# Gated linear attention with carried state, then ternary squared-ReLU feed-forward

A Trainium2 kernel in raw Bass, and a series of changes to it. Each change is traced through the code, then its result is given.

The kernel walks 8 batches of 1024 tokens in units of 256 tokens, two 128-token chunks each, and every engine runs its own unrolled first batch, a `Fori` over the middle batches and an unrolled last batch. A setup phase loads the weights, scales them, makes the feed-forward matrices ternary and prepares the first unit. In each `slot` the tensor engine computes scores, values and state for the current unit, the feed-forward for the previous one and projections or transposes for the next two, while the scalar and vector engines evacuate banks and, with the Pool engine, do the elementwise work. Most working buffers have two halves chosen by `u % 2`, and setup scratch is laid over buffers that only the steady state uses. All order between engines comes from counting semaphores, such as `setup_v`, `ffn_fill`, `ffn_h_done` and `front_full`, awaited at computed values.

## The inputs

The reference program's inputs, by name, type and shape:

~~~text
L0_attn_x: float32 [8, 1024, 256]
L0_attn_Wq: float32 [256, 256]
L0_attn_Wk: float32 [256, 256]
L0_attn_Wv: float32 [256, 256]
L0_attn_Wo: float32 [256, 256]
L0_attn_gw: float32 [1, 16]
L0_attn_sw: float32 [1, 16]
L0_ffn_fast_b: float32 [16, 16]
L0_ffn_w_fc: float32 [1024, 256]
L0_ffn_w_proj: float32 [256, 1024]
L0_ffn_u: float32 [1024, 16]
L0_ffn_v: float32 [16, 256]
L0_ffn_gate: float32 []
~~~

## The kernel

This version passes the check below. Parts that the changes do not touch are left out, as marked.

~~~python
from contextlib import ExitStack
import numpy as np
import concourse.bass as bass
from concourse import mybir
F32 = mybir.dt.float32
F32R = mybir.dt.float32r
F16 = mybir.dt.float16
I32 = mybir.dt.int32
ALU = mybir.AluOpType
ACT = mybir.ActivationFunctionType
AX = mybir.AxisListType
P = 128
B, L, D = 8, 1024, 256
H, HD = 16, 16
HID = 1024
RANK = 16
KT = D // P
HT = HID // P
UNIT = 256
CH = UNIT // P
NU = L // UNIT
PAIRS = H // 2
VG = D + 2 * H
WTOK = 2 * D + VG
EPS = 1e-5
(XT, QK0, VG0, QK1, VG1, KS0, QS0, CUM, QT, KS1, QS1, GCT) = range(12)
FILLS = 12
FRONT_A = (XT, VG0, VG1, CUM, QS0, QS1)
def unit_after(b, u, k):
    return b + (u + k) // NU, (u + k) % NU
def exists(b):
    return not isinstance(b, int) or 0 <= b < B
def upto(b, u, per_unit, k):
    return (b * NU + u) * per_unit + k + 1
def started(value):
    return not isinstance(value, int) or value > 0
def gated_attention_ternary_ffn(nc, x, w_qk, w_qkv_t, wo_t, gates, low_rank, w_fc, w_proj, shapes, out):
    x_v = x.rearrange("b l d -> (b l) d").rearrange("(t c p) d -> t p c d", c=CH, p=P)
    out_v = out.rearrange("b l d -> (b l) d").rearrange("(t c p) d -> t p c d", c=CH, p=P)
    with ExitStack() as ctx:
        def sb(name, shape, dt=F32):
            return ctx.enter_context(nc.sbuf_tensor(name, shape, dt))
        def psum(name):
            return ctx.enter_context(nc.psum_tensor(name, [P, 512], F32))
        def sem(name):
            return ctx.enter_context(nc.semaphore(name))
# ... lines 47 to 50 left out
        head_of_sb = shapes_sb[:, 3 * P:].rearrange("p (t h) -> p t h", t=KT)
        ident16 = sb("ident16", [P, P], F16)
        ones = sb("ones", [P, P])
        w_stage = sb("w_stage", [P, KT, WTOK])
# ... lines 55 to 60 left out
        wfc_l = sb("wfc_l", [P, KT, HID], F32R)
        wproj_t = sb("wproj_t", [P, HT, D], F32R)
        proj_scale = sb("proj_scale", [P, D])
        unscale = sb("unscale", [P, H])
# ... lines 65 to 67 left out
        head_un = sb("head_un", [P, KT])
        gates_sb = sb("gates_sb", [P, 2, KT])
        gw_col, sw_col = gates_sb[:, 0], gates_sb[:, 1]
        sw_diag = sb("sw_diag", [P, KT, H])
        low_rank_sb = sb("low_rank_sb", [RANK, RANK + D + HID + 1])
# ... lines 73 to 76 left out
        fbv = sb("fbv", [RANK, D])
        fc_scale = sb("fc_scale", [P, 3, HT])
        pj_scale = sb("pj_scale", [P, 3, KT])
        inv_proj = sb("inv_proj", [P, D])
# ... lines 81 to 93 left out
        vg = sb("vg", [P, 2, CH, VG])
        parts = sb("parts", [P, CH, 2 * H, 4, HD], F16)
        k_stack = sb("k_stack", [P, 2, CH, PAIRS, P], F16)
        q_diag = sb("q_diag", [P, 2, CH, PAIRS, 2, P], F16)
        q_t = sb("q_t", [P, 2, CH, KT, P])
        exp_neg = sb("exp_neg", [P, CH, 2 * H])
# ... lines 100 to 110 left out
        decay_t = sb("decay_t", [P, 2, CH, KT, P])
        v_pad = sb("v_pad", [P, 2, CH, H, 2 * HD])
        masked = sb("masked", [P, 4, 512])
        state = sb("state", [P, KT, P])
        state_diag = sb("state_diag", [P, KT, P])
        attn = sb("attn", [P, CH, KT, P])
        attn_h = sb("attn_h", [P, 2, CH, KT, P], F32R)
        attn_l = sb("attn_l", [P, 2, CH, KT, P], F32R)
        relu_sq = sb("relu_sq", [P, 4, 512])
        relu, sq = relu_sq[:, 0:2], relu_sq[:, 2:4]
        sq_h = sb("sq_h", [P, 4, 512], F32R)
        sq_l = sb("sq_l", [P, 4, 512], F32R)
        y_both = sb("y_both", [P, 4, CH, D])
        y_scaled, y_out = y_both[:, 0:2], y_both[:, 2:4]
        fc_nat = relu_sq[:].rearrange("p g n -> p (g n)").rearrange("p (t n) -> p t n", t=HT)
        pj_nat = masked[:].rearrange("p g n -> p (g n)").rearrange("p (t n) -> p t n", t=KT)
        qk_nat = y_both[:, 0:2]
        spare_a, spare_b = (y_both[:, g:g + 2].rearrange("p g c n -> p (g c n)").bitcast(F16) for g in (0, 2))
        fc_below, fc_abs = (s.rearrange("p (t n) -> p t n", t=HT) for s in (spare_a, spare_b))
        pj_below = spare_b.rearrange("p (t n) -> p t n", t=KT)
        fc_diag = qk[:, 1].rearrange("p c n -> p (c n)").rearrange("p (t n) -> p t n", t=HT)
        front_a = psum("front_a")
        front_b = psum("front_b")
        score_bank = [psum("score_a"), psum("score_b")]
        attn_bank = psum("attn_bank")
        hid_bank = [psum("hid_a"), psum("hid_b")]
        y_bank = psum("y_bank")
        x_loaded = [sem(f"x_loaded{i}") for i in range(NU)]
        heads_loaded = sem("heads_loaded")
        tokens_w_loaded = sem("tokens_w_loaded")
        fc_loaded = sem("fc_loaded")
        proj_loaded = sem("proj_loaded")
        wo_loaded = sem("wo_loaded")
        zeroed = sem("zeroed")
        setup_v = sem("setup_v")
        setup_pe = sem("setup_pe")
        abs_sums_done = sem("abs_sums_done")
        fc_diag_done = sem("fc_diag_done")
        below_done = sem("below_done")
        wtok_h_done = sem("wtok_h_done")
        ffn_fill = sem("ffn_fill")
        ffn_h_done = sem("ffn_h_done")
        stats_done = sem("stats_done")
        moments_done = sem("moments_done")
# ... lines 155 to 185 left out
        values_done = sem("values_done")
        attn_full = sem("attn_full")
        attn_done = sem("attn_done")
        state_done = sem("state_done")
        state_diag_done = sem("state_diag_done")
        attn_h_done = sem("attn_h_done")
        attn_l_done = sem("attn_l_done")
        hid_full = sem("hid_full")
        relu_done = sem("relu_done")
        sq_done = sem("sq_done")
        sq_h_done = sem("sq_h_done")
        sq_l_done = sem("sq_l_done")
        proj_done = sem("proj_done")
        y_full = sem("y_full")
        y_scaled_done = sem("y_scaled_done")
        y_out_done = sem("y_out_done")
        stored = [sem("stored_even"), sem("stored_odd")]
        V_ROW_MAX, V_HEAD_SCALES, V_SW_DIAG, V_W_STAGE, V_SMALL_READ, V_FC_SCALES, V_PJ_SCALES, V_WTOK, V_FC_TERNARY = (
            1, 5, 6, 7, 10, 12, 14, 16, 17)
        V_PJ_TERNARY, V_FC_LOW, V_DONE = 18, 22, 27
        PE_HEAD_SUM, PE_SMALL = 1, 2
        fc_banks = [hid_bank[0], hid_bank[1], y_bank, attn_bank]
        proj_banks = [*score_bank, *hid_bank]
        def heads_bc(ap, n):
            return ap.unsqueeze(len(ap.shape)).to_broadcast([*ap.shape, n])
        def v_heads(par, c, first, count):
            flat = v_pad[:, par, c].rearrange("p h x -> p (h x)")[:, first * 2 * HD:(first + count) * 2 * HD]
            return flat.rearrange("p (g s e) -> p g s e", s=4, e=HD)[:, :, 0:4:3, :]
        block = ctx.enter_context(nc.Block())
        @block.sync
        def _(sp):
            def load(b, u):
                if not exists(b):
                    return
                if started(upto(b, u, 1, 0) - NU):
                    sp.wait_ge(y_out_done, upto(b, u, 1, 0) - NU)
                sp.dma_start(x_sb[:, u], x_v[b * NU + u]).then_inc(x_loaded[u], 16)
            def store(b, u):
                if not exists(b):
                    return
                sp.wait_ge(y_out_done, upto(b, u, 1, 0))
                sp.dma_start(out_v[b * NU + u], y_out[:, u % 2]).then_inc(stored[u % 2], 16)
            def slot(b, u):
                load(*unit_after(b, u, 3))
                store(*unit_after(b, u, -1))
            load(0, 0)
            sp.dma_start(shapes_sb[:], shapes).then_inc(heads_loaded, 16)
            sp.dma_start(gates_sb[:], gates.rearrange("g p t -> p g t")).then_inc(heads_loaded, 16)
            sp.dma_start(qk_nat, w_qk.rearrange("w (t p) n -> p w t n", p=P)).then_inc(heads_loaded, 16)
            sp.dma_start(w_stage[:, :, 0:3 * D], w_qkv_t.rearrange("(t p) n -> p t n", p=P)).then_inc(tokens_w_loaded, 16)
            sp.dma_start(low_rank_sb[:], low_rank).then_inc(tokens_w_loaded, 16)
            sp.dma_start(wo_stage[:], wo_t.rearrange("(t p) n -> p t n", p=P)).then_inc(wo_loaded, 16)
            load(0, 1)
            load(0, 2)
            for u in range(NU):
                slot(0, u)
            with sp.Fori(1, B - 1) as b:
                for u in range(NU):
                    slot(b, u)
            for u in range(NU):
                slot(B - 1, u)
            slot(B, 0)
            for par in range(2):
                sp.wait_ge(stored[par], 16 * B * NU // 2)
        @block.gpsimd
        def _(pool):
# ... lines 252 to 313 left out
            def slot(b, u):
                nxt, prev, after = unit_after(b, u, 1), unit_after(b, u, -1), unit_after(b, u, 2)
                diagonal_state(b, u, 0)
                attn_parts(b, u, 0)
                waits_to_normalise(*after)
                values_and_decay(*nxt)
                normalise(*after)
                diagonal_state(b, u, 1)
                attn_parts(b, u, 1)
                residual(*prev)
# ... lines 324 to 332 left out
            nc.gpsimd.memset(q_diag[:], 0.0).then_inc(zeroed, 1)
            pool.wait_ge(setup_v, V_FC_SCALES)
            below(fc_nat, HT, fc_scale, fc_below)
            pool.wait_ge(setup_v, V_PJ_SCALES)
            below(pj_nat, KT, pj_scale, pj_below)
            pool.wait_ge(zeroed, 4)
            slot(-1, NU - 1)
# ... lines 340 to 348 left out
        def _(act):
# ... lines 350 to 352 left out
            def rstd_guess(b, u):
                if not exists(b):
                    return
                par = u % 2
                act.wait_ge(ln_ready, upto(b, u, 1, 0))
                nc.scalar.activation(log_var[:, par], var_eps[:, par], ACT.Ln).then_inc(log_var_done, 1)
                act.wait_ge(log_var_done, upto(b, u, 1, 0))
                nc.scalar.activation(guess[:, par], log_var[:, par], ACT.Exp, scale=-0.5).then_inc(guess_done, 1)
            def xt_high(b, u):
                if not exists(b):
                    return
                bank = filled(b, u, XT)
                pb, pu = unit_after(b, u, -NU)
                if exists(pb):
                    act.wait_ge(hid_full, upto(pb, pu, 4, 3))
                nc.scalar.activation(xt_h[:, u], bank[:].rearrange("p (c t n) -> p c t n", c=CH, t=KT),
                                     ACT.Copy).then_inc(xt_h_done, 1)
# ... lines 370 to 386 left out
            def gate_exp(b, u):
                if not exists(b):
                    return
                act.wait_ge(vg_done, upto(b, u, CH, CH - 1))
                pb, pu = unit_after(b, u, -1)
                if exists(pb):
                    act.wait_ge(dens_done, upto(pb, pu, 2, 1))
                nc.scalar.activation(exp_neg[:], vg[:, u % 2, :, D:VG], ACT.Exp, scale=-1.0).then_inc(exp_neg_done, 1)
            def gate_log(b, u):
                if not exists(b):
                    return
                act.wait_ge(dens_done, upto(b, u, 2, 1))
                pb, pu = unit_after(b, u, -1)
                if exists(pb):
                    act.wait_ge(front_full, upto(pb, pu, FILLS, CUM))
                    act.wait_ge(before_step, upto(pb, pu, 2, 1))
                nc.scalar.activation(log_den[:], gate_den[:], ACT.Ln).then_inc(log_den_done, 1)
            def keys_stacked(b, u, c):
                if not exists(b):
                    return
                bank = filled(b, u, [KS0, KS1][c])
                pb, pu = unit_after(b, u, -2)
                if exists(pb):
                    act.wait_ge(score_full, upto(pb, pu, 4 * CH, 4 * CH - 1))
                nc.scalar.activation(k_stack[:, u % 2, c], bank[:].bitcast(F16).rearrange("p (g n) -> p g n", g=PAIRS),
                                     ACT.Copy).then_inc(k_stack_done, 1)
            def queries_stacked(b, u, c):
                if not exists(b):
                    return
                bank = filled(b, u, [QS0, QS1][c])
                if isinstance(b, int) and b == 0 and u < 2:
                    act.wait_ge(zeroed, 4)
                for half in range(2):
                    rows = slice(64 * half, 64 * half + 64)
                    nc.scalar.activation(q_diag[rows, u % 2, c, :, half, :],
                                         bank[rows].bitcast(F16).rearrange("p (g n) -> p g n", g=PAIRS),
                                         ACT.Copy).then_inc(q_diag_done, 1)
            def query_t(b, u):
                if not exists(b):
                    return
                bank = filled(b, u, QT)
                nc.scalar.activation(q_t[:, u % 2], bank[:].rearrange("p (c t n) -> p c t n", c=CH, t=KT),
                                     ACT.Copy).then_inc(q_t_done, 1)
            def decay_exp(b, u):
                if not exists(b):
                    return
                act.wait_ge(log_c_done, upto(b, u, 1, 0))
                pb, pu = unit_after(b, u, -1)
                if exists(pb):
                    act.wait_ge(decay_out_done, upto(pb, pu, 1, 0))
                nc.scalar.activation(decay[:], log_c[:], ACT.Exp, scale=-1.0).then_inc(decay_done, 1)
            def decay_transposed(b, u):
                if not exists(b):
                    return
                bank = filled(b, u, GCT)
                pb, pu = unit_after(b, u, -2)
                if exists(pb):
                    act.wait_ge(attn_done, upto(pb, pu, CH, CH - 1))
                nc.scalar.activation(decay_t[:, u % 2], bank[:].rearrange("p (c t n) -> p c t n", c=CH, t=KT),
                                     ACT.Copy).then_inc(decay_t_done, 1)
# ... lines 447 to 456 left out
            def slot(b, u):
                nxt, prev, after = unit_after(b, u, 1), unit_after(b, u, -1), unit_after(b, u, 2)
                projected(*nxt, 0)
                squares(*prev, 0)
                projected(*nxt, 1)
                gate_exp(*nxt)
                keys_stacked(*nxt, 0)
                gate_log(*nxt)
                queries_stacked(*nxt, 0)
                squares(*prev, 1)
                squares(*prev, 2)
                rstd_guess(*after)
                decay_exp(*nxt)
                query_t(*nxt)
                squares(*prev, 3)
                keys_stacked(*nxt, 1)
                queries_stacked(*nxt, 1)
                decay_transposed(*nxt)
                xt_high(*after)
            def abs_sums(nat, tiles, scales, scratch):
                for t in range(tiles):
                    last = nc.scalar.activation(scratch[:, t], nat[:, t], ACT.Abs, accum_out=scales[:, 0, t:t + 1])
                last.then_inc(abs_sums_done, 1)
            def fc_diagonals():
                act.wait_ge(heads_loaded, 16 * 3)
                act.wait_ge(setup_v, V_FC_SCALES)
                for t in range(HT):
                    last = nc.scalar.activation(fc_diag[:, t], ident_sb, ACT.Copy, scale=fc_scale[:, 0, t:t + 1])
                last.then_inc(fc_diag_done, 1)
            def token_weights_high():
                act.wait_ge(setup_v, V_W_STAGE)
                nc.scalar.activation(wtok_h[:], w_stage[:], ACT.Copy).then_inc(wtok_h_done, 1)
            def fc_high(i):
                act.wait_ge(ffn_fill, i + 1)
                nc.scalar.activation(wfc_h[:, i // 2, 512 * (i % 2):512 * (i % 2) + 512], fc_banks[i][:],
                                     ACT.Copy).then_inc(ffn_h_done, 1)
            def proj_taken(i):
                act.wait_ge(ffn_fill, 4 + i + 1)
                nc.scalar.activation(wproj_t[:, 2 * i:2 * i + 2, :], proj_banks[i][:].rearrange("p (t n) -> p t n", t=2),
                                     ACT.Copy).then_inc(ffn_h_done, 1)
            def set_up():
                first, second = (0, 0), (0, 1)
                rstd_guess(*first)
                act.wait_ge(fc_loaded, 16)
                abs_sums(fc_nat, HT, fc_scale, fc_abs)
                act.wait_ge(proj_loaded, 16)
                act.wait_ge(abs_sums_done, 1)
                abs_sums(pj_nat, KT, pj_scale, pj_below)
                xt_high(*first)
                token_weights_high()
                fc_diagonals()
                projected(*first, 0)
                projected(*first, 1)
                gate_exp(*first)
                gate_log(*first)
                fc_high(0)
                fc_high(1)
                keys_stacked(*first, 0)
                queries_stacked(*first, 0)
                fc_high(2)
                fc_high(3)
                rstd_guess(*second)
                decay_exp(*first)
                proj_taken(0)
                query_t(*first)
                proj_taken(1)
                keys_stacked(*first, 1)
                queries_stacked(*first, 1)
                proj_taken(2)
                proj_taken(3)
                decay_transposed(*first)
                xt_high(*second)
            nc.scalar.preload_act_table_set("natural_log_exp_and_others")
            act.dma_start(fc_nat, w_fc.rearrange("(t p) n -> p t n", p=P)).then_inc(fc_loaded, 16)
            act.dma_start(pj_nat, w_proj.rearrange("(t p) n -> p t n", p=P)).then_inc(proj_loaded, 16)
            set_up()
            for u in range(NU):
                slot(0, u)
            with act.Fori(1, B - 1) as b:
                for u in range(NU):
                    slot(b, u)
            for u in range(NU):
                slot(B - 1, u)
            slot(B, 0)
        @block.vector
        def _(dve):
            steps = [0]
            def count(ins):
                steps[0] += 1
                ins.then_inc(setup_v, 1)
            def step(ins):
                count(ins)
                dve.wait_ge(setup_v, steps[0])
            def head_scales():
                step(nc.vector.tensor_reduce(row_max[:].rearrange("p w t -> p (w t)"),
                                             qk_nat.rearrange("p w t n -> p (w t) n"), AX.X, ALU.max,
                                             apply_absolute_value=True))
                assert steps[0] == V_ROW_MAX
                dve.wait_ge(setup_pe, PE_HEAD_SUM)
                pow2 = head_pow[:].rearrange("p w t -> p (w t)")
# ... lines 557 to 559 left out
                count(nc.vector.tensor_tensor(head_un[:], head_pow[:, 0], head_pow[:, 1], ALU.mult))
                assert steps[0] == V_HEAD_SCALES
                nc.vector.tensor_scalar(sw_diag[:, 0], head_of_sb[:, 0], sw_col[:, 0:1], None, ALU.mult)
                count(nc.vector.tensor_scalar(sw_diag[:, 1], head_of_sb[:, 1], sw_col[:, 1:2], None, ALU.mult))
                assert steps[0] == V_SW_DIAG
            def token_weights():
                for t in range(KT):
                    nc.vector.tensor_scalar(w_stage[:, t, 3 * D:3 * D + H], head_of_sb[:, t], gw_col[:, t:t + 1], None,
                                            ALU.mult)
                dve.wait_ge(setup_pe, PE_SMALL)
                nc.vector.tensor_copy(w_stage[:, :, 3 * D + H:WTOK],
                                      hid_bank[1][:, 0:KT * H].rearrange("p (t h) -> p t h", t=KT))
                dve.wait_ge(tokens_w_loaded, 16 * 2)
                cols = w_stage[:, :, 0:2 * D]
                count(nc.vector.tensor_tensor(cols, cols, hid_bank[0][:].unsqueeze(1).to_broadcast([P, KT, 2 * D]),
                                              ALU.mult))
                assert steps[0] == V_W_STAGE
                count(nc.vector.tensor_scalar(unscale[:], score_bank[1][:, 0:H], 1.0 / HD, None, ALU.mult))
                count(nc.vector.tensor_copy(fbv[:], score_bank[0][0:RANK, 0:D]))
                count(nc.vector.tensor_scalar(ut_sb, ut_sb, gate_sb[:, 0:1], None, ALU.mult))
                assert steps[0] == V_SMALL_READ
            def scales_of(scales, width):
                step(nc.vector.tensor_scalar(scales[:, 0], scales[:, 0], 1.0 / width, 1e-5, ALU.mult, ALU.max))
                nc.vector.tensor_scalar(scales[:, 1], scales[:, 0], 0.5, None, ALU.mult)
                count(nc.vector.tensor_scalar(scales[:, 2], scales[:, 0], -0.5, None, ALU.mult))
            def ternary(nat, tiles, scales, low):
                for t in range(tiles):
                    last = nc.vector.scalar_tensor_tensor(out=nat[:, t], in0=nat[:, t], scalar=scales[:, 1, t:t + 1],
                                                          in1=low[:, t], op0=ALU.is_gt, op1=ALU.subtract)
                count(last)
            def fc_low(i):
                cols = wfc_h[:, i // 2, 512 * (i % 2):512 * (i % 2) + 512]
                dve.wait_ge(ffn_h_done, i + 1)
                count(nc.vector.tensor_tensor(wfc_l[:, i // 2, 512 * (i % 2):512 * (i % 2) + 512], fc_banks[i][:],
                                              cols.bitcast(F32), ALU.subtract))
            def output_weights():
                dve.wait_ge(ffn_fill, 9)
                step(nc.vector.tensor_copy(proj_scale[:], y_bank[:, 0:D]))
                step(nc.vector.reciprocal(inv_proj[:], proj_scale[:]))
                dve.wait_ge(wo_loaded, 16)
                step(nc.vector.tensor_tensor(wo_stage[:], wo_stage[:], inv_proj[:].unsqueeze(1).to_broadcast([P, KT, D]),
                                             ALU.mult))
                step(nc.vector.tensor_copy(wo_h[:], wo_stage[:]))
                count(nc.vector.tensor_tensor(wo_l[:], wo_stage[:], wo_h[:].bitcast(F32), ALU.subtract))
                assert steps[0] == V_DONE
            def set_up():
                first, second = (0, 0), (0, 1)
                nc.vector.memset(before[:], 0.0)
                stats_of(*first)
                waits_for_stats(*first)
                moments_of(*first)
                scalars_of(*first)
                refine_rstd(*first)
                dve.wait_ge(heads_loaded, 16 * 3)
                nc.vector.tensor_copy(ident16[:], ident_sb)
                head_scales()
                token_weights()
                dve.wait_ge(abs_sums_done, 1)
                scales_of(fc_scale, D)
                assert steps[0] == V_FC_SCALES
                dve.wait_ge(abs_sums_done, 2)
                scales_of(pj_scale, HID)
                assert steps[0] == V_PJ_SCALES
                xt_low(*first)
                dve.wait_ge(wtok_h_done, 1)
                for t in range(KT):
                    count(nc.vector.tensor_tensor(wtok_l[:, t], w_stage[:, t], wtok_h[:, t].bitcast(F32), ALU.subtract))
                assert steps[0] == V_WTOK
                dve.wait_ge(below_done, 1)
                ternary(fc_nat, HT, fc_scale, fc_below)
                assert steps[0] == V_FC_TERNARY
                qk_parts(*first, 0)
                dve.wait_ge(below_done, 2)
                ternary(pj_nat, KT, pj_scale, pj_below)
                assert steps[0] == V_PJ_TERNARY
                dens(*first)
                qk_parts(*first, 1)
                sums_before(*first)
                stats_of(*second)
                waits_for_stats(*second)
                moments_of(*second)
                scalars_of(*second)
                fc_low(0)
                fc_low(1)
                fc_low(2)
                fc_low(3)
                clip_log(*first)
                assert steps[0] == V_FC_LOW
                refine_rstd(*second)
                decays(*first)
                output_weights()
                xt_low(*second)
            def stats_of(b, u):
                if not exists(b):
                    return
                dve.wait_ge(x_loaded[u], (b + 1) * 16)
                for c in range(CH):
                    last = nc.vector.bn_stats(stats[:, c], x_sb[:, u, c])
                last.then_inc(stats_done, 1)
            def waits_for_stats(b, u):
                if not exists(b):
                    return
                dve.wait_ge(stats_done, upto(b, u, 1, 0))
            def moments_of(b, u):
                if not exists(b):
                    return
                for c in range(CH):
                    last = nc.vector.bn_aggr(moments[:, u % 2, c], stats[:, c])
                last.then_inc(moments_done, 1)
            def scalars_of(b, u):
# ... lines 670 to 693 left out
            def xt_low(b, u):
                if not exists(b):
                    return
                dve.wait_ge(xt_h_done, upto(b, u, 1, 0))
                nc.vector.tensor_tensor(xt_l[:, u], front_a[:].rearrange("p (c t n) -> p c t n", c=CH, t=KT),
                                        xt_h[:, u].bitcast(F32), ALU.subtract).then_inc(xt_l_done, 1)
            def qk_parts(b, u, c):
                if not exists(b):
                    return
                src = qk[:, u % 2, c].rearrange("p (h e) -> p h e", e=HD)
                dve.wait_ge(part_h_done, upto(b, u, CH, c))
                nc.vector.tensor_tensor(parts[:, c, :, 2, :], src, parts[:, c, :, 0, :],
                                        ALU.subtract).then_inc(part_l_done, 1)
                dve.wait_ge(part_l_done, upto(b, u, CH, c))
                q, k = parts[:, c, 0:H], parts[:, c, H:2 * H]
                nc.vector.tensor_copy(q[:, :, 1::2, :], q[:, :, 0::2, :])
                nc.vector.tensor_copy(k[:, :, 3, :], k[:, :, 0, :])
                nc.vector.tensor_copy(k[:, :, 1, :], k[:, :, 2, :]).then_inc(parts_done, 1)
            def dens(b, u):
                if not exists(b):
                    return
                dve.wait_ge(exp_neg_done, upto(b, u, 1, 0))
                pb, pu = unit_after(b, u, -1)
                if exists(pb):
                    dve.wait_ge(log_den_done, upto(pb, pu, 1, 0))
                nc.vector.tensor_scalar(gate_den[:], exp_neg[:, :, 0:H], 1.0, 1e6, ALU.add, ALU.min).then_inc(dens_done, 1)
                nc.vector.tensor_scalar(write_den[:], exp_neg[:, :, H:2 * H], 1.0, None, ALU.add).then_inc(dens_done, 1)
            def sums_before(b, u):
                if not exists(b):
                    return
                par = u % 2
                dve.wait_ge(log_den_done, upto(b, u, 1, 0))
                if started(upto(b, u, 2, 0) - 1):
                    dve.wait_ge(before_step, upto(b, u, 2, 0) - 1)
                nc.vector.tensor_tensor(before[:, par, 1], before[:, par, 0], log_den[:, 0], ALU.add).then_inc(before_step, 1)
                dve.wait_ge(before_step, upto(b, u, 2, 0))
                if u == NU - 1:
                    nc.vector.memset(before[:, 1 - par, 0], 0.0).then_inc(before_step, 1)
                else:
                    nc.vector.tensor_tensor(before[:, 1 - par, 0], before[:, par, 1], log_den[:, 1],
                                            ALU.add).then_inc(before_step, 1)
# ... lines 735 to 812 left out
            def slot(b, u):
                nxt, prev, after = unit_after(b, u, 1), unit_after(b, u, -1), unit_after(b, u, 2)
                mask(b, u, 0, 0)
                mask(b, u, 0, 1)
                mask(b, u, 0, 2)
                mask(b, u, 0, 3)
                qk_parts(*nxt, 0)
                stats_of(*after)
                split_squares(*prev, 0)
                qk_parts(*nxt, 1)
                dens(*nxt)
                chunk_out(b, u, 0)
                waits_for_stats(*after)
                mask(b, u, 1, 0)
                moments_of(*after)
                mask(b, u, 1, 1)
                scalars_of(*after)
                sums_before(*nxt)
                split_squares(*prev, 1)
                mask(b, u, 1, 2)
                mask(b, u, 1, 3)
                clip_log(*nxt)
                split_squares(*prev, 2)
                refine_rstd(*after)
                decays(*nxt)
                chunk_out(b, u, 1)
                split_squares(*prev, 3)
                xt_low(*after)
                scale_y(*prev)
# ... lines 842 to 851 left out
        def _(pe):
            mm = nc.tensor.matmul
            def head_products():
                pe.wait_ge(heads_loaded, 16 * 3)
                pe.wait_ge(setup_v, V_ROW_MAX)
                mm(score_bank[0][:, 0:2 * KT], same_head_sb, row_max[:].rearrange("p w t -> p (w t)"),
                   start=True, stop=True).then_inc(setup_pe, 1)
                pe.wait_ge(setup_v, V_SW_DIAG)
                for i in range(2 * KT):
                    col = head_inv[:, i // KT, i % KT:i % KT + 1]
                    mm(hid_bank[0][:, i * P:i * P + P], col.to_broadcast([P, P]), ident_sb, start=True, stop=True)
                for m in range(KT):
                    for t in range(KT):
                        mm(hid_bank[1][:, m * H:m * H + H], qk_nat[:, 1, t, m * P:m * P + P], sw_diag[:, t],
                           start=(t == 0), stop=(t == KT - 1))
                for t in range(KT):
# ... lines 868 to 870 left out
                mm(score_bank[0][0:RANK, 0:D], fbt_sb, v_sb, start=True, stop=True).then_inc(setup_pe, 1)
            def fc_weights(i):
                t, g = i // 2, i % 2
                for j in range(4):
                    mm(fc_banks[i][:, j * P:j * P + P], fc_nat[:, 4 * g + j, t * P:t * P + P], fc_diag[:, 4 * g + j],
                       start=(j == 0), stop=False, skip_group_check=True)
                mm(fc_banks[i][:], fbv[:, t * P:t * P + P], ut_sb[:, 512 * g:512 * g + 512],
                   start=False, stop=True, skip_group_check=True).then_inc(ffn_fill, 1)
            def proj_weights(i):
                for j in range(2):
                    for o in range(KT):
                        last = nc.tensor.transpose(proj_banks[i][:, j * D + o * P:j * D + o * P + P],
                                                   pj_nat[:, o, (2 * i + j) * P:(2 * i + j) * P + P], ident_sb)
                last.then_inc(ffn_fill, 1)
            def proj_scale_row():
                for o in range(KT):
                    last = mm(y_bank[:, o * P:o * P + P], pj_scale[:, 0, o:o + 1].to_broadcast([P, P]), ident_sb,
                              start=True, stop=True)
                last.then_inc(ffn_fill, 1)
            def set_up():
                first, second = (0, 0), (0, 1)
                head_products()
                tokens_t(*first)
                pe.wait_ge(setup_v, V_WTOK)
                project(*first, 0)
                project(*first, 1)
                pe.wait_ge(fc_diag_done, 1)
                pe.wait_ge(setup_v, V_FC_TERNARY)
                fc_weights(0)
                fc_weights(1)
                stack_keys(*first, 0)
                stack_queries(*first, 0)
                fc_weights(2)
                fc_weights(3)
                cumulate(*first)
                queries_t(*first)
                pe.wait_ge(setup_v, V_PJ_TERNARY)
                proj_weights(0)
                proj_weights(1)
                stack_keys(*first, 1)
                pe.wait_ge(setup_v, V_FC_LOW - 1)
                proj_weights(2)
                proj_weights(3)
                stack_queries(*first, 1)
                proj_scale_row()
                decay_rows(*first)
                tokens_t(*second)
                pe.wait_ge(ffn_h_done, 8)
                pe.wait_ge(setup_v, V_FC_LOW)
            def tokens_t(b, u):
                if not exists(b):
                    return
                pb, pu = unit_after(b, u, -1)
                if exists(pb):
                    pe.wait_ge(q_diag_done, upto(pb, pu, 2 * CH, 3))
                for c in range(CH):
                    pe.wait_ge(xn_done, upto(b, u, CH, c))
                    for t in range(KT):
                        at = (c * KT + t) * P
                        last = nc.tensor.transpose(front_a[:, at:at + P], xn[:, u % 2, c, t * P:t * P + P], ident_sb)
                last.then_inc(front_full, 1)
            def token_product(bank, u, c, cols, width):
                n = 0
                for t in range(KT):
                    for lhs, rhs in ((xt_h, wtok_h), (xt_h, wtok_l), (xt_l, wtok_h)):
# ... lines 936 to 939 left out
            def project(b, u, c):
# ... lines 941 to 952 left out
                token_product(front_a, u, c, 2 * D, VG).then_inc(front_full, 1)
            def stack_keys(b, u, c):
                if not exists(b):
                    return
                bank = front_b[:].bitcast(F16)
                pe.wait_ge(parts_done, upto(b, u, CH, c))
                if c == 0:
                    pe.wait_ge(part_h_done, upto(b, u, CH, 1))
                else:
                    pe.wait_ge(q_t_done, upto(b, u, 1, 0))
                for g in range(PAIRS):
                    last = nc.tensor.transpose(bank[:, g * P:g * P + P],
                                               parts[:, c, H + 2 * g:H + 2 * g + 2].rearrange("p h s e -> p (h s e)"),
                                               ident16[:])
                last.then_inc(front_full, 1)
            def stack_queries(b, u, c):
                if not exists(b):
                    return
                bank = front_a[:].bitcast(F16)
                if c == 0:
                    pe.wait_ge(vg_done, upto(b, u, CH, 1))
                else:
                    pe.wait_ge(log_c_done, upto(b, u, 1, 0))
                for g in range(PAIRS):
                    last = nc.tensor.transpose(bank[:, g * P:g * P + P],
                                               parts[:, c, 2 * g:2 * g + 2].rearrange("p h s e -> p (h s e)"),
                                               ident16[:])
                last.then_inc(front_full, 1)
            def queries_t(b, u):
                if not exists(b):
                    return
                pe.wait_ge(k_stack_done, upto(b, u, CH, 0))
                for c in range(CH):
                    for t in range(KT):
                        at = (c * KT + t) * P
                        last = nc.tensor.transpose(front_b[:, at:at + P], qk[:, u % 2, c, t * P:t * P + P], ident_sb)
                last.then_inc(front_full, 1)
            def cumulate(b, u):
# ... lines 991 to 996 left out
                mm(cum, ones[:], before[:, u % 2].rearrange("p c h -> p (c h)"),
                   start=False, stop=True).then_inc(front_full, 1)
            def decay_rows(b, u):
                if not exists(b):
                    return
                pe.wait_ge(k_stack_done, upto(b, u, CH, 1))
                pe.wait_ge(decay_rep_done, upto(b, u, 1, 0))
                for c in range(CH):
                    for t in range(KT):
                        at = (c * KT + t) * P
                        last = nc.tensor.transpose(front_b[:, at:at + P], decay_rep[:, c, t * P:t * P + P], ident_sb)
                last.then_inc(front_full, 1)
            def scores(b, u, c, g):
# ... lines 1010 to 1016 left out
                for i in range(2):
                    last = mm(score_bank[g % 2][:, i * 2 * P:(i + 1) * 2 * P], k_stack[:, par, c, 2 * g + i],
                              q_diag[:, par, c, 2 * g + i].rearrange("p s n -> p (s n)"), start=True, stop=True)
                last.then_inc(score_full, 1)
# ... lines 1021 to 1093 left out
            def slot(b, u):
                nxt, prev, after = unit_after(b, u, 1), unit_after(b, u, -1), unit_after(b, u, 2)
                scores(b, u, 0, 0)
                scores(b, u, 0, 1)
                project(*nxt, 0)
                scores(b, u, 0, 2)
                scores(b, u, 0, 3)
                hidden(*prev, 0)
                state_update(b, u, 0)
                values(b, u, 0, 0)
                project(*nxt, 1)
                values(b, u, 0, 1)
                carried(b, u, 0)
                stack_keys(*nxt, 0)
                stack_queries(*nxt, 0)
                hidden(*prev, 1)
                scores(b, u, 1, 0)
                scores(b, u, 1, 1)
                projected(*prev, 0)
                hidden(*prev, 2)
                scores(b, u, 1, 2)
                scores(b, u, 1, 3)
                state_update(b, u, 1)
                cumulate(*nxt)
                values(b, u, 1, 0)
                projected(*prev, 1)
                queries_t(*nxt)
                hidden(*prev, 3)
                stack_keys(*nxt, 1)
                values(b, u, 1, 1)
                carried(b, u, 1)
                stack_queries(*nxt, 1)
                projected(*prev, 2)
                decay_rows(*nxt)
                projected(*prev, 3)
                tokens_t(*after)
                attn_projected(*prev)
            set_up()
            for u in range(NU):
                if u == 1:
                    pe.wait_ge(setup_v, V_DONE)
                slot(0, u)
            with pe.Fori(1, B - 1) as b:
                for u in range(NU):
                    slot(b, u)
            for u in range(NU):
                slot(B - 1, u)
            slot(B, 0)
def kernel(**inputs):
    import concourse.bacc as _bacc
    from concourse.bass_utils import run_bass_kernel_spmd as _run
    a = {k: np.asarray(v) for k, v in inputs.items()}
    heads = np.arange(D) // HD
    arrays = {
        "x": a["L0_attn_x"],
        "w_qk": np.stack([a["L0_attn_Wq"], a["L0_attn_Wk"]]),
        "w_qkv_t": np.concatenate([a[f"L0_attn_W{w}"].T for w in "qkv"], axis=1),
        "wo_t": a["L0_attn_Wo"].T,
        "gates": np.stack([np.tile(a[f"L0_attn_{w}w"].reshape(HD), H).reshape(KT, P).T for w in "gs"]),
# ... lines 1153 to 1161 left out
    args = [nc.dram_tensor(k, v.shape, mybir.dt.from_np(v.dtype), kind="ExternalInput").ap() for k, v in arrays.items()]
    out = nc.dram_tensor("out_y", (B, L, D), F32, kind="ExternalOutput").ap()
# ... lines 1164 to 1167 left out
~~~

## The check

Each version is built for the chip and then run in the instruction-level simulator with its race detector on. The run must end, and the outputs must be finite and agree with the reference within bounds. A version can fail by a data race (a PSUM bank conflict among them), a semaphore race, a deadlock, NaN or inf, wrong values, a read of memory that it has not written, or a refusal by the build. The simulator fills memory that was never written with NaN and refuses most reads of bytes that still belong to an earlier tile.

## Change 1, to the kernel above

~~~diff
--- before.py
+++ after.py
@@ -125,9 +125,10 @@
         fc_nat = relu_sq[:].rearrange("p g n -> p (g n)").rearrange("p (t n) -> p t n", t=HT)
         pj_nat = masked[:].rearrange("p g n -> p (g n)").rearrange("p (t n) -> p t n", t=KT)
         qk_nat = y_both[:, 0:2]
-        spare_a, spare_b = (y_both[:, g:g + 2].rearrange("p g c n -> p (g c n)").bitcast(F16) for g in (0, 2))
-        fc_below, fc_abs = (s.rearrange("p (t n) -> p t n", t=HT) for s in (spare_a, spare_b))
-        pj_below = spare_b.rearrange("p (t n) -> p t n", t=KT)
+        fc_below = k_stack[:, 1].rearrange("p c g n -> p (c g n)").rearrange("p (t n) -> p t n", t=HT)
+        spare = y_both[:, 2:4].rearrange("p g c n -> p (g c n)").bitcast(F16)
+        fc_abs = spare.rearrange("p (t n) -> p t n", t=HT)
+        pj_below = spare.rearrange("p (t n) -> p t n", t=KT)
         fc_diag = qk[:, 1].rearrange("p c n -> p (c n)").rearrange("p (t n) -> p t n", t=HT)
         front_a = psum("front_a")
         front_b = psum("front_b")
@@ -200,8 +201,8 @@
         y_scaled_done = sem("y_scaled_done")
         y_out_done = sem("y_out_done")
         stored = [sem("stored_even"), sem("stored_odd")]
-        V_ROW_MAX, V_HEAD_SCALES, V_SW_DIAG, V_W_STAGE, V_SMALL_READ, V_FC_SCALES, V_PJ_SCALES, V_WTOK, V_FC_TERNARY = (
-            1, 5, 6, 7, 10, 12, 14, 16, 17)
+        V_ROW_MAX, V_HEAD_SCALES, V_SW_DIAG, V_FC_SCALES, V_W_STAGE, V_SMALL_READ, V_PJ_SCALES, V_WTOK, V_FC_TERNARY = (
+            1, 5, 6, 8, 9, 12, 14, 16, 17)
         V_PJ_TERNARY, V_FC_LOW, V_DONE = 18, 22, 27
         PE_HEAD_SUM, PE_SMALL = 1, 2
         fc_banks = [hid_bank[0], hid_bank[1], y_bank, attn_bank]
@@ -230,8 +231,6 @@
                 store(*unit_after(b, u, -1))
             load(0, 0)
             sp.dma_start(shapes_sb[:], shapes).then_inc(heads_loaded, 16)
-            sp.dma_start(gates_sb[:], gates.rearrange("g p t -> p g t")).then_inc(heads_loaded, 16)
-            sp.dma_start(qk_nat, w_qk.rearrange("w (t p) n -> p w t n", p=P)).then_inc(heads_loaded, 16)
             sp.dma_start(w_stage[:, :, 0:3 * D], w_qkv_t.rearrange("(t p) n -> p t n", p=P)).then_inc(tokens_w_loaded, 16)
             sp.dma_start(low_rank_sb[:], low_rank).then_inc(tokens_w_loaded, 16)
             sp.dma_start(wo_stage[:], wo_t.rearrange("(t p) n -> p t n", p=P)).then_inc(wo_loaded, 16)
@@ -526,9 +525,11 @@
                 proj_taken(3)
                 decay_transposed(*first)
                 xt_high(*second)
-            nc.scalar.preload_act_table_set("natural_log_exp_and_others")
+            act.dma_start(qk_nat, w_qk.rearrange("w (t p) n -> p w t n", p=P)).then_inc(heads_loaded, 16)
+            act.dma_start(gates_sb[:], gates.rearrange("g p t -> p g t")).then_inc(heads_loaded, 16)
             act.dma_start(fc_nat, w_fc.rearrange("(t p) n -> p t n", p=P)).then_inc(fc_loaded, 16)
             act.dma_start(pj_nat, w_proj.rearrange("(t p) n -> p t n", p=P)).then_inc(proj_loaded, 16)
+            nc.scalar.preload_act_table_set("natural_log_exp_and_others")
             set_up()
             for u in range(NU):
                 slot(0, u)
@@ -613,10 +614,10 @@
                 dve.wait_ge(heads_loaded, 16 * 3)
                 nc.vector.tensor_copy(ident16[:], ident_sb)
                 head_scales()
-                token_weights()
                 dve.wait_ge(abs_sums_done, 1)
                 scales_of(fc_scale, D)
                 assert steps[0] == V_FC_SCALES
+                token_weights()
                 dve.wait_ge(abs_sums_done, 2)
                 scales_of(pj_scale, HID)
                 assert steps[0] == V_PJ_SCALES
@@ -629,12 +630,12 @@
                 ternary(fc_nat, HT, fc_scale, fc_below)
                 assert steps[0] == V_FC_TERNARY
                 qk_parts(*first, 0)
+                dens(*first)
+                qk_parts(*first, 1)
+                sums_before(*first)
                 dve.wait_ge(below_done, 2)
                 ternary(pj_nat, KT, pj_scale, pj_below)
                 assert steps[0] == V_PJ_TERNARY
-                dens(*first)
-                qk_parts(*first, 1)
-                sums_before(*first)
                 stats_of(*second)
                 waits_for_stats(*second)
                 moments_of(*second)
~~~

The change moves `fc_below` from `y_both` into `k_stack[:, 1]`, issues the `qk_nat` and `gates_sb` loads from the scalar queue, and reorders the vector setup with renumbered `setup_v` thresholds. Two things are to be checked: whether `ternary` has finished reading `fc_below` before `keys_stacked` first writes `k_stack[:, 1]`, and whether every `setup_v` wait still names the step that produces its data.

`fc_below` now covers the 2048 fp16 elements of `k_stack[:, 1]` (2 × 8 × 128), the same as 8 tiles of 256. `ternary(fc_nat, HT, fc_scale, fc_below)` reads it on the vector engine, and its last instruction is `setup_v` 17. The tensor engine waits for `V_FC_TERNARY` before `fc_weights(0)`, which raises `ffn_fill` to 1, and `fc_high(0)` waits for that. `keys_stacked` writes half `u % 2`: setup uses half 0, and half 1 is first written for unit (0, 1) in the scalar `slot(0, 0)`, behind `fc_high(0)`. The reads are over by then.

`V_SW_DIAG` is 6. `scales_of` counts two steps, giving 8. `token_weights` gives 9 for `w_stage` and 12 after the three small reads; the next `scales_of` gives 14, `wtok_l` 16, and the two `ternary` calls 17 and 18. Every constant matches its assertion.

The first `abs_sums` stands ahead of `token_weights_high` on the scalar engine, so the earlier vector wait needs nothing from `token_weights`. Pool's `V_PJ_SCALES` is met before `dens`. `heads_loaded` still receives three loads, 48 in all.

Verdict: it passes the check.

Result: the version passed the check.

## Change 2, on top of change 1

~~~diff
--- before.py
+++ after.py
@@ -231,6 +231,8 @@
                 store(*unit_after(b, u, -1))
             load(0, 0)
             sp.dma_start(shapes_sb[:], shapes).then_inc(heads_loaded, 16)
+            sp.dma_start(gates_sb[:], gates.rearrange("g p t -> p g t")).then_inc(heads_loaded, 16)
+            sp.dma_start(qk_nat, w_qk.rearrange("w (t p) n -> p w t n", p=P)).then_inc(heads_loaded, 16)
             sp.dma_start(w_stage[:, :, 0:3 * D], w_qkv_t.rearrange("(t p) n -> p t n", p=P)).then_inc(tokens_w_loaded, 16)
             sp.dma_start(low_rank_sb[:], low_rank).then_inc(tokens_w_loaded, 16)
             sp.dma_start(wo_stage[:], wo_t.rearrange("(t p) n -> p t n", p=P)).then_inc(wo_loaded, 16)
@@ -525,11 +527,9 @@
                 proj_taken(3)
                 decay_transposed(*first)
                 xt_high(*second)
-            act.dma_start(qk_nat, w_qk.rearrange("w (t p) n -> p w t n", p=P)).then_inc(heads_loaded, 16)
-            act.dma_start(gates_sb[:], gates.rearrange("g p t -> p g t")).then_inc(heads_loaded, 16)
+            nc.scalar.preload_act_table_set("natural_log_exp_and_others")
             act.dma_start(fc_nat, w_fc.rearrange("(t p) n -> p t n", p=P)).then_inc(fc_loaded, 16)
             act.dma_start(pj_nat, w_proj.rearrange("(t p) n -> p t n", p=P)).then_inc(proj_loaded, 16)
-            nc.scalar.preload_act_table_set("natural_log_exp_and_others")
             set_up()
             for u in range(NU):
                 slot(0, u)
~~~

The change returns the `gates_sb` and `qk_nat` loads from the scalar queue to the sync queue and puts the activation table preload back ahead of the scalar queue's weight loads. Two things are to be checked: whether `heads_loaded` reaches `16 * 3` only when all three of its loads have landed, and whether every reader of `qk_nat` and `gates_sb` is ordered after that count.

Three transfers raise `heads_loaded`: `shapes_sb`, `gates_sb` and `qk_nat`, all on the sync queue. Each adds 16, so the sum is 48; the scalar queue's two loads count on `fc_loaded` and `proj_loaded`. The Trainium skill, "DMA: Bandwidth & Descriptors", says that the engines of one transfer finish independently and that partial counts do not tell which bytes have landed. `16 * 3` is the whole sum, so no mixture of partial counts reaches it.

On the vector engine `dve.wait_ge(heads_loaded, 16 * 3)` stands ahead of `head_scales`, which reduces `qk_nat` and multiplies by `sw_col`, and ahead of `token_weights`, which uses `gw_col`. `head_products` opens with the same wait before its matmuls on `qk_nat[:, 1, t, m * P:m * P + P]`.

`qk_nat` lies in `y_both[:, 0:2]`. The setup scratch is elsewhere: `fc_below` in `k_stack[:, 1]`, `fc_abs` and `pj_below` in `y_both[:, 2:4]`. The table preload again precedes the scalar queue's loads and still precedes `set_up()`, which holds the first activation.

Verdict: it passes the check.

Result: the version passed the check.

## Change 3, on top of change 1

~~~diff
--- before.py
+++ after.py
@@ -207,6 +207,7 @@
         PE_HEAD_SUM, PE_SMALL = 1, 2
         fc_banks = [hid_bank[0], hid_bank[1], y_bank, attn_bank]
         proj_banks = [*score_bank, *hid_bank]
+        PROJ_FILL, SCALE_ROW_FILL, FFN_FILLS = (4, 5, 7, 8), 6, 9
         def heads_bc(ap, n):
             return ap.unsqueeze(len(ap.shape)).to_broadcast([*ap.shape, n])
         def v_heads(par, c, first, count):
@@ -490,7 +491,7 @@
                 nc.scalar.activation(wfc_h[:, i // 2, 512 * (i % 2):512 * (i % 2) + 512], fc_banks[i][:],
                                      ACT.Copy).then_inc(ffn_h_done, 1)
             def proj_taken(i):
-                act.wait_ge(ffn_fill, 4 + i + 1)
+                act.wait_ge(ffn_fill, PROJ_FILL[i] + 1)
                 nc.scalar.activation(wproj_t[:, 2 * i:2 * i + 2, :], proj_banks[i][:].rearrange("p (t n) -> p t n", t=2),
                                      ACT.Copy).then_inc(ffn_h_done, 1)
             def set_up():
@@ -509,22 +510,22 @@
                 gate_exp(*first)
                 gate_log(*first)
                 fc_high(0)
-                fc_high(1)
                 keys_stacked(*first, 0)
                 queries_stacked(*first, 0)
+                fc_high(1)
                 fc_high(2)
                 fc_high(3)
                 rstd_guess(*second)
+                query_t(*first)
                 decay_exp(*first)
                 proj_taken(0)
-                query_t(*first)
+                keys_stacked(*first, 1)
                 proj_taken(1)
-                keys_stacked(*first, 1)
                 queries_stacked(*first, 1)
+                decay_transposed(*first)
+                xt_high(*second)
                 proj_taken(2)
                 proj_taken(3)
-                decay_transposed(*first)
-                xt_high(*second)
             act.dma_start(qk_nat, w_qk.rearrange("w (t p) n -> p w t n", p=P)).then_inc(heads_loaded, 16)
             act.dma_start(gates_sb[:], gates.rearrange("g p t -> p g t")).then_inc(heads_loaded, 16)
             act.dma_start(fc_nat, w_fc.rearrange("(t p) n -> p t n", p=P)).then_inc(fc_loaded, 16)
@@ -650,6 +651,7 @@
                 decays(*first)
                 output_weights()
                 xt_low(*second)
+                dve.wait_ge(ffn_fill, FFN_FILLS)
             def stats_of(b, u):
                 if not exists(b):
                     return
@@ -898,9 +900,9 @@
                 pe.wait_ge(fc_diag_done, 1)
                 pe.wait_ge(setup_v, V_FC_TERNARY)
                 fc_weights(0)
-                fc_weights(1)
                 stack_keys(*first, 0)
                 stack_queries(*first, 0)
+                fc_weights(1)
                 fc_weights(2)
                 fc_weights(3)
                 cumulate(*first)
~~~

The change names the `ffn_fill` positions, reorders scalar setup, moves `fc_weights(1)` behind the first stacked queries, and adds a closing vector wait. Two things are to be checked: whether each `PROJ_FILL` threshold is reached only after `proj_weights` has filled the bank `proj_taken` reads, and whether the new scalar and tensor orders leave no cycle of waits through `q_t_done`, `log_c_done` and `ffn_h_done`.

In the tensor engine's order `fc_weights(0)` to `fc_weights(3)` raise `ffn_fill` to 1 through 4, `proj_weights(0)` to `proj_weights(3)` to 5 through 8, and `proj_scale_row` to 9. `PROJ_FILL[i] + 1` is 5, 6, 8 and 9, while the four banks are full at 5, 6, 7 and 8. Each threshold lies at or past its own fill.

`query_t(*first)` stands behind `fc_high(3)`, whose count 4 precedes `queries_t` on the tensor engine, and `queries_t` needs only `k_stack_done` 1 from the earlier `keys_stacked(*first, 0)`. So `q_t_done` reaches 1 and `stack_keys(*first, 1)` runs. The four `fc_high` calls give `fc_low` its `ffn_h_done` counts 1 to 4, so the vector engine passes to `clip_log` and `setup_v` passes 21.

`decay_rows` needs `k_stack_done` 2, behind `proj_taken(0)` at 5. `tokens_t(*second)` needs `q_diag_done` 4, behind `proj_taken(1)` at 6. Both fills are already made. `ffn_fill` 9 precedes `decay_rows`, so the last two `proj_taken` calls bring `ffn_h_done` to 8, and the new vector wait repeats the 9 of `output_weights`.

Verdict: it passes the check.

Result: the version passed the check.

## Change 4, on top of change 3

~~~diff
--- before.py
+++ after.py
@@ -595,7 +595,7 @@
                 count(nc.vector.tensor_tensor(wfc_l[:, i // 2, 512 * (i % 2):512 * (i % 2) + 512], fc_banks[i][:],
                                               cols.bitcast(F32), ALU.subtract))
             def output_weights():
-                dve.wait_ge(ffn_fill, 9)
+                dve.wait_ge(ffn_fill, SCALE_ROW_FILL + 1)
                 step(nc.vector.tensor_copy(proj_scale[:], y_bank[:, 0:D]))
                 step(nc.vector.reciprocal(inv_proj[:], proj_scale[:]))
                 dve.wait_ge(wo_loaded, 16)
@@ -909,16 +909,16 @@
                 queries_t(*first)
                 pe.wait_ge(setup_v, V_PJ_TERNARY)
                 proj_weights(0)
+                stack_keys(*first, 1)
                 proj_weights(1)
-                stack_keys(*first, 1)
                 pe.wait_ge(setup_v, V_FC_LOW - 1)
+                proj_scale_row()
+                stack_queries(*first, 1)
+                decay_rows(*first)
+                tokens_t(*second)
                 proj_weights(2)
                 proj_weights(3)
-                stack_queries(*first, 1)
-                proj_scale_row()
-                decay_rows(*first)
-                tokens_t(*second)
-                pe.wait_ge(ffn_h_done, 8)
+                pe.wait_ge(ffn_h_done, 6)
                 pe.wait_ge(setup_v, V_FC_LOW)
             def tokens_t(b, u):
                 if not exists(b):
@@ -1135,6 +1135,7 @@
             for u in range(NU):
                 if u == 1:
                     pe.wait_ge(setup_v, V_DONE)
+                    pe.wait_ge(ffn_h_done, 8)
                 slot(0, u)
             with pe.Fori(1, B - 1) as b:
                 for u in range(NU):
~~~

The change moves `proj_scale_row`, `decay_rows` and `tokens_t` ahead of the last two `proj_weights`, lowers the `output_weights` threshold, and splits the `ffn_h_done` wait across the first two slots. Two things are to be checked: whether `ffn_fill` at `SCALE_ROW_FILL + 1` implies that `proj_scale_row` has filled `y_bank`, and whether `pj_nat` is fully read before `mask` overwrites `masked`.

In the new tensor order `proj_weights(0)` raises `ffn_fill` to 5, `proj_weights(1)` to 6, `proj_scale_row` to 7, and the last two `proj_weights` to 8 and 9. `SCALE_ROW_FILL + 1` is 7. The increment sits on the last matmul of `proj_scale_row`, and the Trainium skill, "TensorE: Matmul & The Clock Gate", says that matmuls complete in program order. At 7 `y_bank` is therefore full. Its earlier content was read by `fc_low(2)`, which is `setup_v` 21, the `V_FC_LOW - 1` awaited before the row. The `PROJ_FILL` thresholds 5, 6, 8 and 9 equal the fills of their banks.

`pj_nat` lies over `masked` and is last read by `proj_weights(3)`, count 9. The vector setup ends with `dve.wait_ge(ffn_fill, FFN_FILLS)`, 9, and `mask` comes after it in the vector `slot`.

`ffn_h_done` 6 covers four `fc_high` calls and the two `proj_taken` calls that read the score banks. In `slot(0, 0)` `hidden` and `projected` receive unit (-1, 3), for which `exists` is false; before slot 1 the tensor engine waits for 8.

Verdict: it passes the check.

Result: the version passed the check.

## Change 5, on top of change 3

~~~diff
--- before.py
+++ after.py
@@ -595,7 +595,7 @@
                 count(nc.vector.tensor_tensor(wfc_l[:, i // 2, 512 * (i % 2):512 * (i % 2) + 512], fc_banks[i][:],
                                               cols.bitcast(F32), ALU.subtract))
             def output_weights():
-                dve.wait_ge(ffn_fill, 9)
+                dve.wait_ge(ffn_fill, SCALE_ROW_FILL + 1)
                 step(nc.vector.tensor_copy(proj_scale[:], y_bank[:, 0:D]))
                 step(nc.vector.reciprocal(inv_proj[:], proj_scale[:]))
                 dve.wait_ge(wo_loaded, 16)
~~~

The change lowers the `ffn_fill` count for which `output_weights` waits from 9 to `SCALE_ROW_FILL + 1`. Two things are to be checked: whether `proj_scale_row` has written `y_bank` by the time `ffn_fill` reaches that count in the tensor engine's order, and whether the later wait for `FFN_FILLS` still keeps vector writes to `masked` behind the last read of `pj_nat`.

The tensor order is that of the version it starts from: `proj_weights(0)` and `proj_weights(1)` bring `ffn_fill` to 5 and 6, `proj_weights(2)` to 7, `proj_weights(3)` to 8, and after `stack_queries(*first, 1)` comes `proj_scale_row` with 9. `SCALE_ROW_FILL + 1` is 7, so the wait in `output_weights` is met when `proj_weights(2)` has filled `hid_bank[0]`. The four transposes of `proj_weights(3)`, the stacked queries and both matmuls of `proj_scale_row` are still to come.

The next vector instruction copies `y_bank[:, 0:D]` to `proj_scale`, while `proj_scale_row` writes the same columns of that bank. Nothing in the count of 7 orders the two. The Trainium skill, "PSUM — Partial Sum Buffer", calls access by two engines to one bank and quadrant at once a collision that can corrupt reads. A read that comes wholly before the row finds what `fc_weights(2)` left, and `inv_proj` then scales `wo_stage` wrongly.

The second place holds: `dve.wait_ge(ffn_fill, FFN_FILLS)` at 9 follows `proj_weights(3)`, the last reader of `pj_nat`, and precedes every `mask`. The race on `y_bank` comes earlier.

Verdict: it fails with a data race.

Result: the version failed with a data race.

~~~text
PsumBankConflict: PSUM bank conflict (core 0): DVE READ(y_bank) and the earlier PE WRITE(y_bank) both use PSUM bank 7, partitions 0-31, and nothing orders them: the earlier instruction is PE instruction #116 and engine DVE is only synchronized with PE instructions through #102. Two engines may not access one 2048-byte PSUM bank within the same 32-partition quadrant at the same time, reads included and whether or not their bytes overlap (here partitions 0-127 on PE and 0-127 on DVE): the bank is one single-ported RAM per partition and the hardware does not arbitrate. On trn2 the NEFF runs to completion and NRT reports TRAINIUM_NC_ERROR_TYPE_PSUM_COLLISION (NRT_EXEC_COMPLETED_WITH_ERR, code 1004), a colliding read can return corrupted data and a colliding Activation or DVE write is mostly dropped; measured for every pairing of a PE write, an Activation read or write and a DVE read or write in one block, clean across quadrants and across banks. Order the two with a semaphore wait, or put them on different banks. (neuron-cc's scheduler fences such pairs, in a pass concourse does not run; Tile serializes the accesses to each PSUM bank.)
[cut]
~~~

## Change 6, on top of change 1

~~~diff
--- before.py
+++ after.py
@@ -125,10 +125,9 @@
         fc_nat = relu_sq[:].rearrange("p g n -> p (g n)").rearrange("p (t n) -> p t n", t=HT)
         pj_nat = masked[:].rearrange("p g n -> p (g n)").rearrange("p (t n) -> p t n", t=KT)
         qk_nat = y_both[:, 0:2]
-        fc_below = k_stack[:, 1].rearrange("p c g n -> p (c g n)").rearrange("p (t n) -> p t n", t=HT)
-        spare = y_both[:, 2:4].rearrange("p g c n -> p (g c n)").bitcast(F16)
-        fc_abs = spare.rearrange("p (t n) -> p t n", t=HT)
-        pj_below = spare.rearrange("p (t n) -> p t n", t=KT)
+        spare_a, spare_b = (y_both[:, g:g + 2].rearrange("p g c n -> p (g c n)").bitcast(F16) for g in (0, 2))
+        fc_below, fc_abs = (s.rearrange("p (t n) -> p t n", t=HT) for s in (spare_a, spare_b))
+        pj_below = spare_b.rearrange("p (t n) -> p t n", t=KT)
         fc_diag = qk[:, 1].rearrange("p c n -> p (c n)").rearrange("p (t n) -> p t n", t=HT)
         front_a = psum("front_a")
         front_b = psum("front_b")
~~~

The change puts `fc_below` back into the first half of `y_both`, which `qk_nat` also occupies, and keeps the reordered vector setup. Two things are to be checked: whether `head_products` has finished reading `qk_nat` before `below` writes `fc_below` at `V_FC_SCALES`, and whether `fc_abs` and `pj_below` in `spare_b` are used strictly one after the other.

`V_FC_SCALES` is 8 in this order, and `scales_of(fc_scale, D)` runs before `token_weights`. Pool waits for 8 and then runs `below` into `fc_below`. What the vector engine has awaited from the tensor engine by step 8 is `PE_HEAD_SUM`, `setup_pe` 1, in `head_scales`; its wait for `PE_SMALL`, `setup_pe` 2, stands inside `token_weights`, after step 8.

`head_products` starts its second part at `V_SW_DIAG`, 6, and there reads `qk_nat[:, 1, t, m * P:m * P + P]` into `hid_bank[1]`. `qk_nat[:, 1]` begins 512 fp32 elements into `y_both`, which is 1024 fp16 elements, and tile 4 of `fc_below` begins at 4 × 256 = 1024. Two more vector steps after 6 release Pool, and its write of tile 4 in `y_both` is unordered with the tensor engine's reads of the key weights. On a chip those weights can be replaced by the values of `fc_below` before they are multiplied.

`spare_b` holds: the scalar engine waits for `abs_sums_done` 1 between `fc_abs` and `pj_below`, and Pool writes `pj_below` at 14, behind the vector wait for `abs_sums_done` 2.

Verdict: it fails with a data race.

Result: the version failed with a data race.

~~~text
RaceCondition: Single-core race (core 0)
WRITE(y_both) without proper synchronization with prior op READ(y_both) which is PE instruction #6, but this WRITE is only synchronized with PE instructions through #1.
Prior Instruction I-3382 :  PE Matmult out=[dt.float32@hid_b_set:[[512, 128], [1, 16]]] in=[dt.float32@sw_diag_set:[[32, 128], [1, 16]], dt.float32@y_both_set+512:[[2048, 128], [1, 128]]] start_tensor_calc=True stop_tensor_calc=False tile_size=(128, 128) tile_position=(0, 0) 
[cut]
~~~

## Change 7, to the kernel above

~~~diff
--- before.py
+++ after.py
@@ -906,16 +906,16 @@
                 queries_t(*first)
                 pe.wait_ge(setup_v, V_PJ_TERNARY)
                 proj_weights(0)
+                stack_keys(*first, 1)
                 proj_weights(1)
-                stack_keys(*first, 1)
                 pe.wait_ge(setup_v, V_FC_LOW - 1)
+                proj_scale_row()
+                stack_queries(*first, 1)
+                decay_rows(*first)
+                tokens_t(*second)
                 proj_weights(2)
                 proj_weights(3)
-                stack_queries(*first, 1)
-                proj_scale_row()
-                decay_rows(*first)
-                tokens_t(*second)
-                pe.wait_ge(ffn_h_done, 8)
+                pe.wait_ge(ffn_h_done, 6)
                 pe.wait_ge(setup_v, V_FC_LOW)
             def tokens_t(b, u):
                 if not exists(b):
@@ -1132,6 +1132,7 @@
             for u in range(NU):
                 if u == 1:
                     pe.wait_ge(setup_v, V_DONE)
+                    pe.wait_ge(ffn_h_done, 8)
                 slot(0, u)
             with pe.Fori(1, B - 1) as b:
                 for u in range(NU):
~~~

The change moves `proj_scale_row`, `decay_rows` and `tokens_t` ahead of the last two `proj_weights` and defers the full `ffn_h_done` wait to the second slot. Two things are to be checked: whether the `ffn_fill` count in each `proj_taken` implies that its own bank is filled, and whether the wait in `output_weights` keeps `mask` from writing `masked` before `pj_nat` is read.

`proj_taken(i)` still waits for `4 + i + 1`: 5, 6, 7 and 8. The new tensor order makes 5 and 6 with `proj_weights(0)` and `proj_weights(1)`, but 7 with `proj_scale_row`, 8 with `proj_weights(2)` and 9 with `proj_weights(3)`. Count 7 therefore says that `y_bank` is full, while `proj_taken(2)` reads `proj_banks[2]`, which is `hid_bank[0]`.

The scalar engine reaches `proj_taken(2)` right after `queries_stacked(*first, 1)`. `tokens_t(*second)` waits for `q_diag_done` 4, made by those stacked queries, and `proj_weights(2)` follows it. That wait covers nothing behind the queries, so the scalar read of `hid_a` and the tensor write into it are unordered. A read ahead of the write copies the old `fc_weights(0)` block into `wproj_t[:, 4:6, :]`; a simultaneous one collides in the bank. `proj_taken(3)` has the same fault on `hid_bank[1]`, with 8 against 9, and is met later because it follows in scalar order.

The second place holds: `output_weights` waits for 9, made by `proj_weights(3)`, the last reader of `pj_nat`, and `mask` comes after it on the vector engine.

Verdict: it fails with a data race.

Result: the version failed with a data race.

~~~text
PsumBankConflict: PSUM bank conflict (core 0): PE WRITE(hid_a) and the earlier Activation READ(hid_a) both use PSUM bank 5, partitions 0-31, and nothing orders them: the earlier instruction is Activation instruction #49 and engine PE is only synchronized with Activation instructions through #48. Two engines may not access one 2048-byte PSUM bank within the same 32-partition quadrant at the same time, reads included and whether or not their bytes overlap (here partitions 0-127 on Activation and 0-127 on PE): the bank is one single-ported RAM per partition and the hardware does not arbitrate. On trn2 the NEFF runs to completion and NRT reports TRAINIUM_NC_ERROR_TYPE_PSUM_COLLISION (NRT_EXEC_COMPLETED_WITH_ERR, code 1004), a colliding read can return corrupted data and a colliding Activation or DVE write is mostly dropped; measured for every pairing of a PE write, an Activation read or write and a DVE read or write in one block, clean across quadrants and across banks. Order the two with a semaphore wait, or put them on different banks. (neuron-cc's scheduler fences such pairs, in a pass concourse does not run; Tile serializes the accesses to each PSUM bank.)
[cut]
~~~
